# A change to a kernel

A Trainium2 kernel in raw Bass. Each change is traced through the code before it is run; then its result is given, and at the end why.

## The inputs

From the reference program:

~~~python
kernel_name = 'mk_cond_resid_d4_seqx_r4_1d0675'
~~~

The reference program's inputs, by name, type and shape:

~~~text
x: float32 [32, 256, 256]
cond_512: float32 [32, 128]
L0_cond_down_project: float32 [256, 64]
L0_cond_down_gamma: float32 [128, 64]
L0_cond_down_beta: float32 [128, 64]
L0_cond_up_project: float32 [64, 256]
L0_cond_up_gamma: float32 [128, 256]
L0_cond_up_beta: float32 [128, 256]
L1_cond_weight: float32 [256, 256]
L1_cond_bias: float32 [256]
L1_cond_affine_w: float32 [256, 128]
L1_cond_affine_b: float32 [256]
L2_cond_k_aff_w: float32 [256, 128]
L2_cond_k_aff_b: float32 [256]
L2_cond_k_w: float32 [256, 256]
L2_cond_k_b: float32 [256]
L2_cond_o_aff_w: float32 [256, 128]
L2_cond_o_aff_b: float32 [256]
L2_cond_o_w: float32 [256, 256]
L2_cond_o_b: float32 [256]
L3_cond_W_dec: float32 [128, 7710]
L3_cond_b_dec: float32 [7710]
L3_cond_V: float32 [30, 256]
~~~

## The kernel

This version passes the check below. Parts that the changes do not touch are left out, as marked.

~~~python
from contextlib import ExitStack
import numpy as np
import concourse.bass as bass
from concourse import mybir
F32 = mybir.dt.float32
BF16 = mybir.dt.bfloat16
ALU = mybir.AluOpType
ACT = mybir.ActivationFunctionType
AX = mybir.AxisListType
P = 128
C = 2
H, DH = 16, 16
G = 8
NU = 32
CLAMP = 256.0
EPS = 1e-8
PARTS = 3
UNROLL = 4
PER_BANK = 8
PA_STYLE1, PA_STYLEK, PA_DEMOD1, PA_N = 0, 2, 4, 6
PB_STYLEO, PB_DEMODO, PB_ULAST, PB_U = 0, 2, 4, 5
def build(nc, xT, condT, gb_down, gb_up, dproj, uproj, w1T, bias1, aff1T, affb1, wkT, affkT, affbk, kb,
          woT, affoT, affbo, ob, wdec, bdec, bdec_last, vmat, ident, outT):
    B, _, _, S = xT.shape
    D = C * P
    HID = uproj.shape[0]
    K = vmat.shape[0]
    CD = condT.shape[0]
    GAIN = float(np.float32(1.0) / np.sqrt(CD).astype(np.float32))
    SCALE = 1.0 / float(np.sqrt(DH))
    PB_N = PB_U + C * K
    NROW = 2 * HID + 2 * D + D
    R_DG, R_DB, R_UG, R_UB, R_DK = 0, HID, 2 * HID, 2 * HID + D, 2 * HID + 2 * D
    W = C * S
    assert W == 512 and S == 2 * P and D == H * DH
    with ExitStack() as ctx:
        def sb(name, shape, dt=F32):
            return ctx.enter_context(nc.sbuf_tensor(name, shape, dt))
        def psum(name):
            return ctx.enter_context(nc.psum_tensor(name, [P, W], F32))
        def sem(name):
            return ctx.enter_context(nc.semaphore(name))
        rows_dram = nc.dram_tensor("rows_dram", [B, NROW], F32).ap()
        cond = sb("cond", [CD, B])
        dpj, upj = sb("dpj", [P, C, HID]), sb("upj", [HID, D])
        w1s, wks, wos = sb("w1s", [P, C, D]), sb("wks", [P, C, D]), sb("wos", [P, C, D])
        afb = sb("afb", [P, 3, C])
        b1s, obs = sb("b1s", [P, C]), sb("obs", [P, C])
        kbs = sb("kbs", [P, D])
        bds, bdl = sb("bds", [P, C, K]), sb("bdl", [K, 1])
        vms = sb("vms", [K, D])
        idn = sb("idn", [P, P])
        rows = sb("rows", [B, NROW])
        pa_all, pb_all = sb("pa_all", [P, B, PA_N]), sb("pb_all", [P, B, PB_N])
# ... lines 55 to 62 left out
        w1, wk, wo = sb("w1", [P, C, D]), sb("wk", [P, C, D]), sb("wo", [P, C, D])
# ... lines 64 to 67 left out
        kx = sb("kx", [P, 2, W])
        k3 = sb("k3", [P, 2, PARTS, W])
        v3, a3 = sb("v3", [P, PARTS, W]), sb("a3", [P, PARTS, W])
        bk, bv = sb("bk", [P, PARTS * G * W]), sb("bv", [P, PARTS * G * W])
        smax, ssum, sinv = sb("smax", [P, NU]), sb("ssum", [P, NU]), sb("sinv", [P, NU])
        sc, ex, pr = sb("sc", [P, W]), sb("ex", [P, W]), sb("pr", [P, W])
        av, on, ot = sb("av", [P, W]), sb("on", [P, W]), sb("ot", [P, W])
        zz, x3 = sb("zz", [P, W]), sb("x3", [P, W])
        rr = sb("rr", [K, S])
        xo = sb("xo", [P, 2, W])
        at = (D + 1) * K
        wds = bv[:, 0:at]
        afs = [bv[0:CD, at + n * D:at + (n + 1) * D] for n in range(3)]
        at += 3 * D
        gbd, gbu = bv[0:CD, at:at + 2 * HID], bv[0:CD, at + 2 * HID:at + 2 * HID + 2 * D]
        ps_h, ps_f, ps_1, ps_k = (psum(n) for n in ("ps_h", "ps_f", "ps_1", "ps_k"))
        ps_t, ps_o = ps_1, ps_k
        ps_g = ctx.enter_context(nc.psum_tensor("ps_g", [P, NU // PER_BANK, W], F32))
        magnitude = ps_g[:, :, 0:PER_BANK * PARTS * H].rearrange("p b (u m h) -> p m b u h", u=PER_BANK, m=PARTS)
        ld_small = sem("ld_small")
        ld_wdec = sem("ld_wdec")
        rows_out = sem("rows_out")
        x_in = [sem("x_in0"), sem("x_in1")]
        bc_in = [sem("bc_in0"), sem("bc_in1")]
        out_st = [sem("out_st0"), sem("out_st1")]
        bk_in, bv_in = sem("bk_in"), sem("bv_in")
        bv_pool = sem("bv_pool")
        zero_k, zero_v = sem("zero_k"), sem("zero_v")
        su_pe, su_act, su_dve = sem("su_pe"), sem("su_act"), sem("su_dve")
        pa_ready, pb_ready, w1_ready, wo_ready = sem("pa_ready"), sem("pb_ready"), sem("w1_ready"), sem("wo_ready")
        wd_half, wu_half = sem("wd_half"), sem("wu_half")
        wd_ready, wu_ready, wk_ready = sem("wd_ready"), sem("wu_ready"), sem("wk_ready")
        down_done, up_done, l1_done, key_done = sem("down_done"), sem("up_done"), sem("l1_done"), sem("key_done")
        hid_ready, x1_ready, y1_ready, yc_ready, x2_ready = (
            sem("hid_ready"), sem("x1_ready"), sem("y1_ready"), sem("yc_ready"), sem("x2_ready"))
        kx_ready, k0_ready, k1_ready, k3_ready = sem("kx_ready"), sem("k0_ready"), sem("k1_ready"), sem("k3_ready")
        v0_ready, v1_ready, v3_ready = sem("v0_ready"), sem("v1_ready"), sem("v3_ready")
# ... lines 105 to 111 left out
        r_done, rr_ready, l3_done, xo_ready = sem("r_done"), sem("rr_ready"), sem("l3_done"), sem("xo_ready")
        def after(eng, s, b, per=1):
            if isinstance(b, int) and b < 0:
                return
            eng.wait_ge(s, (b + 1) * per if per > 1 else b + 1)
        def pair_count(b, par):
            return (b - par) * 8 + 16
        VALUE_BLOCKS = [(32 * q + 16 * v, 32 * q + 16 * a, a, v) for q in range(4) for v in range(2) for a in range(2)]
        ON_POOL = 5
        def halves(t):
            return t.bitcast(BF16)
        N_SMALL = 21
        SU_STY, SU_STY2, SU_VAR, SU_ROWS, SU_U = 3, 5, 6, 11, 18
        FIRST, LAST = 4, 28
        assert B % UNROLL == 0 and LAST + 3 < B
        def has(b):
            return not isinstance(b, int) or 0 <= b < B
        def steps(eng, step):
            for i in range(-4, FIRST):
                step(i, i % UNROLL)
            with eng.Fori(FIRST, LAST - UNROLL + 1, UNROLL) as i:
                for j in range(UNROLL):
                    step(i + j, j)
            for i in range(LAST, B + 1):
                step(i, i % UNROLL)
        block = ctx.enter_context(nc.Block())
        @block.sync
        def _(sp):
            small = [(cond[:, :], condT), (afs[0], aff1T), (afs[1], affkT), (afs[2], affoT),
                     (afb[:, 0, :], affb1), (afb[:, 1, :], affbk), (afb[:, 2, :], affbo),
                     (w1s[:, :, :], w1T), (wks[:, :, :], wkT), (wos[:, :, :], woT),
                     (gbd, gb_down), (gbu, gb_up),
                     (dpj[:, :, :], dproj), (upj[:, :], uproj), (b1s[:, :], bias1), (obs[:, :], ob),
                     (kbs[:, :], kb.to_broadcast([P, D])), (bds[:, :, :], bdec), (bdl[:, :], bdec_last),
                     (vms[:, :], vmat), (idn[:, :], ident)]
            assert len(small) == N_SMALL
            for dst, src in small:
                sp.dma_start(dst, src).then_inc(ld_small, 16)
            sp.dma_start(wds, wdec).then_inc(ld_wdec, 16)
            sp.dma_start(xin[:, 0, :], xT[0].rearrange("p c s -> p (c s)")).then_inc(x_in[0], 16)
            sp.dma_start(xin[:, 1, :], xT[1].rearrange("p c s -> p (c s)")).then_inc(x_in[1], 16)
            sp.wait_ge(su_dve, SU_ROWS)
            sp.dma_start(rows_dram, rows[:, :]).then_inc(rows_out, 16)
            sp.wait_ge(rows_out, 16)
            for b in range(2):
                sp.dma_start(bc[:, b, :], rows_dram[b:b + 1, :].to_broadcast([P, NROW])).then_inc(bc_in[b], 16)
            def keys_to_diagonal(b, slot):
                after(sp, k3_ready, b)
                after(sp, s_done, b - 1)
                dst = bk[:, :].rearrange("p (w t n) -> p w t n", w=PARTS, t=G)
                for t in range(G):
                    sp.dma_start(dst[16 * t:16 * t + 16, :, t, :], k3[16 * t:16 * t + 16, slot, :, :]).then_inc(bk_in, 16)
            def values_to_diagonal(b):
                after(sp, av_done, b - 1)
                after(sp, v3_ready, b)
                dst = bv[:, :].rearrange("p (w a t n) -> p w a t n", w=PARTS, a=2, t=G)
                src = v3[:, :, :].rearrange("p w (v n) -> p w v n", v=2)
                for to, at, a, v in VALUE_BLOCKS[ON_POOL:]:
                    sp.dma_start(dst[to:to + 16, :, a, to // 16, :], src[at:at + 16, :, v, :]).then_inc(bv_in, 16)
            sp.wait_ge(zero_k, 1)
            keys_to_diagonal(0, 0)
            sp.wait_ge(zero_v, 1)
            values_to_diagonal(0)
            keys_to_diagonal(1, 1)
            with sp.Fori(2, B - 1, 2) as b:
                keys_to_diagonal(b, 0)
                values_to_diagonal(b - 1)
                keys_to_diagonal(b + 1, 1)
                values_to_diagonal(b)
            values_to_diagonal(B - 1)
        @block.tensor
        def _(pe):
            pe.wait_ge(ld_small, 16 * N_SMALL)
            for n in range(3):
                for c in range(C):
                    mm = pe.matmul(ps_h[:, (n * C + c) * B:(n * C + c + 1) * B], afs[n][:, c * P:(c + 1) * P],
                                   cond[:, :], start=True, stop=True, skip_group_check=True)
            mm.then_inc(su_pe, 1)
            pe.matmul(ps_f[0:B, 0:2 * HID], cond[:, :], gbd, start=True, stop=True)
            pe.matmul(ps_1[0:B, :], cond[:, :], gbu, start=True, stop=True).then_inc(su_pe, 1)
            pe.wait_ge(su_act, 1)
            pe.wait_ge(su_dve, SU_STY2)
            for n, sq in ((0, x2[:, 0, :]), (1, x2[:, 1, :])):
                for o in range(C):
# ... lines 196 to 199 left out
            for c in range(C):
                mm = pe.matmul(ps_g[0:B, 0, 0:D], sty2[:, 1, c, :], x3[:, c * D:(c + 1) * D],
                               start=(c == 0), stop=(c == C - 1))
            mm.then_inc(su_pe, 1)
            pe.wait_ge(ld_wdec, 16)
            banks = (ps_g[:, 1, :], ps_g[:, 2, :], ps_g[:, 3, :], ps_h[:, :])
            for c in range(C):
                for k in range(K):
                    bank, at = banks[2 * c + k // 16], (k % 16) * B
                    mm = pe.matmul(bank[:, at:at + B], wds[:, c * P * K + k:c * P * K + k + (P - 1) * K + 1:K],
                                   cond[:, :], start=True, stop=True, skip_group_check=True)
            mm.then_inc(su_pe, 1)
            pe.wait_ge(su_dve, SU_VAR)
            pe.matmul(ps_k[0:K, 0:B], wds[:, D * K:(D + 1) * K], cond[:, :], start=True, stop=True).then_inc(su_pe, 1)
            pe.wait_ge(su_dve, SU_U)
            def last_row(b):
                return min(b, B - 1) if isinstance(b, int) else b
            def down(b, par):
                after(pe, wd_ready, b)
                pe.wait_ge(x_in[par], pair_count(b, par))
                after(pe, hid_ready, b - 1)
                after(pe, rr_ready, b - 5)
                for c in range(C):
                    mm = pe.matmul(ps_h[0:HID, 0:S], wd[:, c, :], xin[:, par, c * S:(c + 1) * S],
                                   start=(c == 0), stop=(c == C - 1))
                mm.then_inc(down_done, 1)
            def up(b):
                after(pe, wu_ready, b)
                after(pe, hid_ready, b)
                after(pe, x1_ready, b - 1)
                after(pe, xo_ready, b - 5)
                for c in range(C):
                    mm = pe.matmul(ps_f[:, c * S:(c + 1) * S], wu[:, c * P:(c + 1) * P], hid[:, :],
                                   start=True, stop=True, skip_group_check=True)
                mm.then_inc(up_done, 1)
            def l1(b):
                after(pe, w1_ready, b)
# ... lines 237 to 239 left out
                for o in range(C):
                    for c in range(C):
                        mm = pe.matmul(ps_1[:, o * S:(o + 1) * S], w1[:, c, o * P:(o + 1) * P],
                                       x1[:, c * S:(c + 1) * S], start=(c == 0), stop=(c == C - 1),
                                       skip_group_check=True)
                mm.then_inc(l1_done, 1)
            def key(b, slot):
                after(pe, wk_ready, b)
                after(pe, x2_ready, b)
                after(pe, kx_ready, b - 1)
                after(pe, z_ready, b - 4)
                for a in range(2):
                    for c in range(C):
                        mm = pe.matmul(ps_k[:, a * D:(a + 1) * D], x2[:, slot, c * S + a * P:c * S + (a + 1) * P],
                                       wk[:, c, :], start=(c == 0), stop=(c == C - 1), skip_group_check=True)
                mm.then_inc(key_done, 1)
            def grouped(g, diag, at, col_step, rows3, row_at, row_step):
                diag, rows3 = halves(diag), halves(rows3)
                for w in range(PARTS):
                    lo = 2 * (w * G * W + at) + 1
                    moving = rows3[:, 0:PARTS - w, 2 * row_at + 1:2 * (row_at + row_step * (H - 1)) + 2:2 * row_step]
                    out = ps_g[:, g // PER_BANK, (g % PER_BANK) * PARTS * H + w * H:(g % PER_BANK + 1) * PARTS * H]
                    mm = pe.matmul(out, diag[:, lo:lo + 2 * col_step * (P - 1) + 1:2 * col_step], moving,
                                   start=(g % PER_BANK == 0 and w == 0), stop=(g % PER_BANK == PER_BANK - 1 and w == PARTS - 1),
                                   skip_group_check=True)
                return mm
            def scores(b, slot):
                after(pe, bk_in, b, 16 * G)
                after(pe, k3_ready, b)
                after(pe, av_ready, b - 2)
                for u in range(NU):
                    mm = grouped(u, bk[:, :], u, NU, k3[:, slot, :, :], u, NU)
                mm.then_inc(s_done, 1)
            def attend(b):
                after(pe, bv_in, b, 16 * (16 - ON_POOL))
# ... lines 275 to 289 left out
            def out_proj(b):
                after(pe, wo_ready, b)
                after(pe, ot_ready, b)
                after(pe, z_ready, b - 1)
                after(pe, kx_ready, last_row(b + 3))
                for o in range(C):
                    for c in range(C):
                        mm = pe.matmul(ps_o[:, o * S:(o + 1) * S], wo[:, c, o * P:(o + 1) * P],
                                       ot[:, c * S:(c + 1) * S], start=(c == 0), stop=(c == C - 1),
                                       skip_group_check=True)
                mm.then_inc(o_done, 1)
# ... lines 301 to 309 left out
            def l3_out(b):
# ... lines 311 to 316 left out
                mm.then_inc(l3_done, 1)
            def step(i, j):
                if has(i + 1):
                    scores(i + 1, (j + 1) % 2)
                if has(i + 3):
                    l1(i + 3)
                if has(i - 1):
                    l3_in(i - 1)
                if has(i):
                    attend(i)
                if has(i + 3):
                    key(i + 3, (j + 3) % UNROLL)
                if has(i - 1):
                    l3_out(i - 1)
                if has(i + 4):
                    down(i + 4, j % 2)
                if has(i):
                    turn(i)
                if has(i + 4):
                    up(i + 4)
                if has(i):
                    out_proj(i)
            steps(pe, step)
        @block.scalar
        def _(act):
            act.wait_ge(ld_small, 16 * N_SMALL)
            act.activation(x2[:, 0, :], w1s[:, :, :].rearrange("p c d -> p (c d)"), ACT.Square)
            act.activation(x2[:, 1, :], wos[:, :, :].rearrange("p c d -> p (c d)"), ACT.Square)
            act.activation(x3[:, :], wks[:, :, :].rearrange("p c d -> p (c d)"), ACT.Square).then_inc(su_act, 1)
            act.wait_ge(su_dve, SU_VAR)
            act.activation(dt1[:, :, :, :], dem[:, :, :, :], ACT.Sqrt)
            act.activation(rk1[:, :], rk0[:, :], ACT.Sqrt).then_inc(su_act, 1)
            act.wait_ge(su_dve, SU_U)
            def load_x(b, par):
                after(act, x1_ready, b - 2)
                act.dma_start(xin[:, par, :], xT[bass.ds(b, 1), :, :, :].rearrange("o p c s -> p (o c s)")).then_inc(x_in[par], 16)
            def load_bc(b, par):
                after(act, wk_ready, b - 2)
                after(act, wd_ready, b - 2)
                after(act, wu_ready, b - 2)
                act.dma_start(bc[:, par, :], rows_dram[bass.ds(b, 1), :].to_broadcast([P, NROW])).then_inc(bc_in[par], 16)
            def store(b, par):
                after(act, xo_ready, b)
                act.dma_start(outT[bass.ds(b, 1), :, :, :].rearrange("o p c s -> p (o c s)"), xo[:, par, :]).then_inc(out_st[par], 16)
            def make_w1(b):
                after(act, wk_ready, b - 1)
                after(act, y1_ready, b - 1)
                act.copy(pa[:, :], pa_all[:, bass.ds(b, 1), :].rearrange("p o n -> p (o n)")).then_inc(pa_ready, 1)
                after(act, pa_ready, b)
                after(act, l1_done, b - 1)
                for c in range(C):
                    ins = act.activation(w1[:, c, :], w1s[:, c, :], ACT.Copy, scale=pa[:, PA_STYLE1 + c:PA_STYLE1 + c + 1])
                ins.then_inc(w1_ready, 1)
            def make_wo(b):
                after(act, r_done, b - 1)
                after(act, rr_ready, b - 1)
                act.copy(pb[:, :], pb_all[:, bass.ds(b, 1), :].rearrange("p o n -> p (o n)")).then_inc(pb_ready, 1)
                after(act, pb_ready, b)
                after(act, o_done, b - 1)
                for c in range(C):
                    ins = act.activation(wo[:, c, :], wos[:, c, :], ACT.Copy, scale=pb[:, PB_STYLEO + c:PB_STYLEO + c + 1])
                ins.then_inc(wo_ready, 1)
            def relu(b):
                after(act, down_done, b)
                after(act, up_done, b - 1)
                act.activation(hid[:, :], ps_h[0:HID, 0:S], ACT.Relu).then_inc(hid_ready, 1)
            def y(b):
                after(act, l1_done, b)
# ... lines 385 to 389 left out
                ins.then_inc(y1_ready, 1)
            def least(out, done, ready, b):
                after(act, done, b)
                act.copy(out[:, :].rearrange("p (b u h) -> p b u h", b=NU // PER_BANK, u=PER_BANK),
                         magnitude[:, PARTS - 1]).then_inc(ready, 1)
            def least_scores(b):
                after(act, ex_ready, b - 1)
                least(sc, s_done, slo_ready, b)
            def least_attended(b):
                after(act, on_ready, b - 1)
                least(av, av_done, alo_ready, b)
# ... lines 401 to 405 left out
            def take_turned(b):
                after(act, t_done, b)
                after(act, o_done, b - 1)
                act.copy(ot[:, :], ps_t[:, :]).then_inc(ot_ready, 1)
# ... lines 410 to 416 left out
            def r(b):
                after(act, r_done, b)
                after(act, l3_done, b - 1)
                act.activation(rr[:, :], ps_h[0:K, 0:S], ACT.Identity, bias=pb[0:K, PB_ULAST:PB_ULAST + 1]).then_inc(rr_ready, 1)
            def step(i, j):
                if has(i + 4) and (not isinstance(i, int) or i + 4 >= 2):
                    load_x(i + 4, j % 2)
                    load_bc(i + 4, j % 2)
                if has(i - 1):
                    z(i - 1)
                if has(i + 1):
                    least_scores(i + 1)
                if has(i + 3):
                    y(i + 3)
                if has(i - 1):
                    r(i - 1)
                if has(i + 1):
                    exp(i + 1)
                if has(i):
                    make_wo(i)
                if has(i + 4):
                    make_w1(i + 4)
                if has(i):
                    least_attended(i)
                if has(i + 4):
                    relu(i + 4)
                if has(i):
                    take_turned(i)
                if has(i - 1):
                    store(i - 1, (j + 1) % 2)
            steps(act, step)
            for par in range(2):
                act.wait_ge(out_st[par], 16 * B // 2)
        @block.gpsimd
        def _(pool):
            pool.memset(bk[:, :], 0.0).then_inc(zero_k, 1)
            pool.wait_ge(su_pe, 5)
            pool.memset(bv[:, :], 0.0).then_inc(zero_v, 1)
            def v_parts(b):
                after(pool, v0_ready, b)
                pool.tensor_tensor(v3[:, 1, :], v3[:, 0, :], halves(v3[:, 0, :])[:, 1::2], ALU.subtract).then_inc(v1_ready, 1)
                after(pool, v1_ready, b)
                pool.tensor_tensor(v3[:, 2, :], v3[:, 1, :], halves(v3[:, 1, :])[:, 1::2], ALU.subtract).then_inc(v3_ready, 1)
            def some_values_to_diagonal(b):
                pool.wait_ge(zero_v, 1)
                after(pool, v3_ready, b)
                after(pool, av_done, b - 1)
                dst = bv[:, :].rearrange("p (w a t n) -> p w a t n", w=PARTS, a=2, t=G)
                src = v3[:, :, :].rearrange("p w (v n) -> p w v n", v=2)
                for to, at, a, v in VALUE_BLOCKS[0:ON_POOL]:
                    pool.dma_start(dst[to:to + 16, :, a, to // 16, :], src[at:at + 16, :, v, :]).then_inc(bv_pool, 16)
            def make_x2(b, slot):
                after(pool, yc_ready, b)
                after(pool, x1_ready, b)
                after(pool, x3_ready, b - UNROLL)
                after(pool, key_done, b - UNROLL)
                pool.tensor_tensor(x2[:, slot, :], x1[:, :], yc[:, :], ALU.add).then_inc(x2_ready, 1)
            def probs(b):
                after(pool, inv_ready, b)
                after(pool, ex_ready, b)
                after(pool, a0_ready, b - 1)
                pool.tensor_tensor(pr[:, :].rearrange("p (u j) -> p u j", j=H), ex[:, :].rearrange("p (u j) -> p u j", j=H),
                                   sinv[:, :].unsqueeze(2).to_broadcast([P, NU, H]), ALU.mult).then_inc(pr_ready, 1)
            def make_x3(b, slot):
                after(pool, z_ready, b)
                after(pool, x2_ready, b)
                after(pool, r_done, b - 1)
                after(pool, xo_ready, b - 1)
                pool.tensor_tensor(x3[:, :], x2[:, slot, :], zz[:, :], ALU.add).then_inc(x3_ready, 1)
            def step(i, j):
                if has(i - 1):
                    make_x3(i - 1, (j - 1) % UNROLL)
                if has(i + 3):
                    make_x2(i + 3, (j + 3) % UNROLL)
                if has(i + 1):
                    v_parts(i + 1)
                    probs(i + 1)
                    some_values_to_diagonal(i + 1)
            steps(pool, step)
        @block.vector
        def _(dve):
            count = [0]
            def setup(ins):
                count[0] += 1
                ins.then_inc(su_dve, 1)
                dve.wait_ge(su_dve, count[0])
            dve.wait_ge(su_pe, 1)
            styles = ps_h[:, 0:3 * C * B].rearrange("p (n c b) -> p n c b", n=3, c=C)
            for n in range(3):
                for c in range(C):
                    ins = dve.tensor_scalar(sty[:, n, c, :], styles[:, n, c, :], GAIN if n == 0 else 1.0,
# ... lines 508 to 515 left out
            dve.tensor_copy(pb_all[:, :, PB_STYLEO:PB_STYLEO + 2].rearrange("p b c -> p c b"), sty[:, 2, :, :])
            dve.wait_ge(su_pe, 3)
            dve.tensor_scalar(rk0[:, :], ps_g[0:B, 0, 0:D], EPS, None, ALU.add)
            setup(dve.tensor_scalar(dem[:, :, :, :].rearrange("p n c b -> p (n c b)"), ps_k[:, 0:2 * C * B], EPS, None, ALU.add))
# ... lines 520 to 535 left out
                setup(ins)
            dve.tensor_copy(pa_all[:, :, PA_DEMOD1:PA_DEMOD1 + 2].rearrange("p b c -> p c b"), dem[:, 0, :, :])
            dve.tensor_copy(pb_all[:, :, PB_DEMODO:PB_DEMODO + 2].rearrange("p b c -> p c b"), dem[:, 1, :, :])
            dve.wait_ge(su_pe, 4)
            banks = (ps_g[:, 1, :], ps_g[:, 2, :], ps_g[:, 3, :], ps_h[:, :])
            for c in range(C):
                for half in range(2):
                    k0, k1 = 16 * half, min(K, 16 * half + 16)
                    src = banks[2 * c + half][:, 0:(k1 - k0) * B].rearrange("p (k b) -> p k b", b=B)
                    dst = pb_all[:, :, PB_U + c * K + k0:PB_U + c * K + k1].rearrange("p b k -> p k b")
                    dve.tensor_tensor(dst, src, bds[:, c, k0:k1].unsqueeze(2).to_broadcast([P, k1 - k0, B]), ALU.add)
            setup(dve.memset(pb_all[:, :, PB_ULAST:PB_ULAST + 1], 0.0))
            dve.wait_ge(su_pe, 5)
            setup(dve.tensor_scalar(pb_all[0:K, :, PB_ULAST], ps_k[0:K, 0:B], bdl[:, 0:1], None, ALU.add))
            assert count[0] == SU_U
            def make_weights(b, par):
                dve.wait_ge(bc_in[par], pair_count(b, par))
                row = bc[:, par, :]
                after(dve, down_done, b - 1)
                both = [P, C, HID]
                dve.tensor_tensor(wd[:, :, :], dpj[:, :, :], row[:, R_DG:R_DG + HID].unsqueeze(1).to_broadcast(both),
                                  ALU.mult).then_inc(wd_half, 1)
                after(dve, up_done, b - 1)
                dve.tensor_tensor(wu[:, :], upj[:, :], row[0:HID, R_UG:R_UG + D], ALU.mult).then_inc(wu_half, 1)
                after(dve, wd_half, b)
                dve.tensor_tensor(wd[:, :, :], wd[:, :, :], row[:, R_DB:R_DB + HID].unsqueeze(1).to_broadcast(both),
                                  ALU.add).then_inc(wd_ready, 1)
                after(dve, wu_half, b)
                dve.tensor_tensor(wu[:, :], wu[:, :], row[0:HID, R_UB:R_UB + D], ALU.add).then_inc(wu_ready, 1)
            def make_wk(b, par):
                after(dve, pa_ready, b)
# ... lines 567 to 571 left out
            def make_x1(b, par):
                after(dve, up_done, b)
                after(dve, l1_done, b - 1)
                after(dve, x2_ready, b - 1)
                dve.scalar_tensor_tensor(out=x1[:, :], in0=xin[:, par, :], scalar=2.0, in1=ps_f[:, :],
                                         op0=ALU.mult, op1=ALU.add).then_inc(x1_ready, 1)
            def clip(b):
                after(dve, y1_ready, b)
                after(dve, x2_ready, b - 1)
                dve.tensor_scalar(yc[:, :], y1[:, :], -CLAMP, CLAMP, ALU.max, ALU.min).then_inc(yc_ready, 1)
            def take_keys(b, slot):
                after(dve, key_done, b)
                after(dve, v0_ready, b - 2)
                dve.tensor_tensor(kx[:, slot, :].rearrange("p (a n) -> p a n", a=2), ps_k[:, :].rearrange("p (a n) -> p a n", a=2),
                                  kbs[:, :].unsqueeze(1).to_broadcast([P, 2, D]), ALU.add).then_inc(kx_ready, 1)
            def keys(b, slot):
                after(dve, kx_ready, b)
                after(dve, s_done, b - 2)
                parts = k3[:, slot, :, :]
                dve.transpose(parts[:, 0, :], kx[:, slot, :].rearrange("p (a h d) -> p h a d", a=2, h=H)).then_inc(k0_ready, 1)
                after(dve, k0_ready, b)
                dve.tensor_tensor(parts[:, 1, :], parts[:, 0, :], halves(parts[:, 0, :])[:, 1::2], ALU.subtract).then_inc(k1_ready, 1)
                after(dve, k1_ready, b)
                dve.tensor_tensor(parts[:, 2, :], parts[:, 1, :], halves(parts[:, 1, :])[:, 1::2], ALU.subtract).then_inc(k3_ready, 1)
            def turn_values(b, slot):
                after(dve, kx_ready, b)
                after(dve, bv_in, b - 1, 16 * (16 - ON_POOL))
                after(dve, bv_pool, b - 1, 16 * ON_POOL)
                dve.transpose(v3[:, 0, :].rearrange("p (v d g) -> p d v g", v=2, d=DH),
                              kx[:, slot, :].rearrange("p (a j d) -> p d a j", a=2, j=H)).then_inc(v0_ready, 1)
            def add_magnitudes(out, lo_ready, mid_ready, ready, b):
                out = out[:, :].rearrange("p (b u h) -> p b u h", b=NU // PER_BANK, u=PER_BANK)
                after(dve, lo_ready, b)
                dve.tensor_tensor(out, magnitude[:, 1], out, ALU.add).then_inc(mid_ready, 1)
                after(dve, mid_ready, b)
                dve.tensor_tensor(out, magnitude[:, 0], out, ALU.add).then_inc(ready, 1)
# ... lines 608 to 620 left out
            def prob_parts(b):
                after(dve, pr_ready, b)
                after(dve, av_done, b - 1)
                dve.transpose(a3[:, 0, :], pr[:, :].rearrange("p (v g j) -> p g v j", v=2, j=H)).then_inc(a0_ready, 1)
                after(dve, a0_ready, b)
                dve.tensor_tensor(a3[:, 1, :], a3[:, 0, :], halves(a3[:, 0, :])[:, 1::2], ALU.subtract).then_inc(a1_ready, 1)
                after(dve, a1_ready, b)
                dve.tensor_tensor(a3[:, 2, :], a3[:, 1, :], halves(a3[:, 1, :])[:, 1::2], ALU.subtract).then_inc(a3_ready, 1)
            def turn_attended(b):
                after(dve, av_ready, b)
                after(dve, t_done, b - 1)
                dve.transpose(on[:, :].rearrange("p (v h d) -> p h v d", v=2, h=H),
                              av[:, :].rearrange("p (g a h) -> p h a g", a=2, h=H)).then_inc(on_ready, 1)
            def make_out(b, par):
                after(dve, l3_done, b)
                after(dve, x3_ready, b)
                if not isinstance(b, int) or b >= 2:
                    dve.wait_ge(out_st[par], (b - par) * 8)
                dve.tensor_tensor(xo[:, par, :], x3[:, :], ps_f[:, :], ALU.add).then_inc(xo_ready, 1)
            def step(i, j):
                if has(i + 3):
                    make_wk(i + 3, (j + 1) % 2)
                if has(i + 1):
                    softmax_shift(i + 1)
                if has(i + 3):
                    clip(i + 3)
                if has(i + 1):
                    softmax_sum(i + 1)
                    turn_values(i + 1, (j + 1) % 2)
                if has(i + 4):
                    make_weights(i + 4, j % 2)
                if has(i):
                    add_magnitudes(av, alo_ready, amid_ready, av_ready, i)
                if has(i + 3):
                    take_keys(i + 3, (j + 1) % 2)
                if has(i):
                    turn_attended(i)
                if has(i - 1):
                    make_out(i - 1, (j + 1) % 2)
                if has(i + 3):
                    keys(i + 3, (j + 1) % 2)
                if has(i + 4):
                    make_x1(i + 4, j % 2)
                if has(i + 1):
                    prob_parts(i + 1)
            steps(dve, step)
def kernel(x, cond_512, L0_cond_down_project, L0_cond_down_gamma, L0_cond_down_beta, L0_cond_up_project,
           L0_cond_up_gamma, L0_cond_up_beta, L1_cond_weight, L1_cond_bias, L1_cond_affine_w, L1_cond_affine_b,
           L2_cond_k_aff_w, L2_cond_k_aff_b, L2_cond_k_w, L2_cond_k_b, L2_cond_o_aff_w, L2_cond_o_aff_b,
           L2_cond_o_w, L2_cond_o_b, L3_cond_W_dec, L3_cond_b_dec, L3_cond_V):
    import numpy as _np
    import concourse.bacc as _bacc
    from concourse import mybir as _mybir
    from concourse.bass_utils import run_bass_kernel_spmd as _run
    B, S, D = x.shape
    K = L3_cond_V.shape[0]
    def chunks(w):
        w = _np.asarray(w)
        return w.reshape(D // 128, 128, -1).transpose(1, 0, 2)
    def column(v):
        return _np.asarray(v).reshape(D // 128, 128).T
    arrays = {
        "xT": _np.asarray(x).transpose(0, 2, 1).reshape(B, D // 128, 128, S).transpose(0, 2, 1, 3),
        "condT": _np.asarray(cond_512).T,
        "gb_down": _np.concatenate([_np.asarray(L0_cond_down_gamma), _np.asarray(L0_cond_down_beta)], 1),
        "gb_up": _np.concatenate([_np.asarray(L0_cond_up_gamma), _np.asarray(L0_cond_up_beta)], 1),
        "dproj": chunks(L0_cond_down_project),
        "uproj": _np.asarray(L0_cond_up_project),
        "w1T": chunks(_np.asarray(L1_cond_weight).T),
        "bias1": column(L1_cond_bias),
        "aff1T": _np.asarray(L1_cond_affine_w).T,
        "affb1": column(L1_cond_affine_b),
        "wkT": chunks(_np.asarray(L2_cond_k_w).T),
        "affkT": _np.asarray(L2_cond_k_aff_w).T,
        "affbk": column(L2_cond_k_aff_b),
        "kb": _np.asarray(L2_cond_k_b).reshape(1, D),
        "woT": chunks(_np.asarray(L2_cond_o_w).T),
        "affoT": _np.asarray(L2_cond_o_aff_w).T,
        "affbo": column(L2_cond_o_aff_b),
        "ob": column(L2_cond_o_b),
        "wdec": _np.asarray(L3_cond_W_dec),
        "bdec": chunks(_np.asarray(L3_cond_b_dec)[:D * K].reshape(D, K)),
        "bdec_last": _np.asarray(L3_cond_b_dec)[D * K:].reshape(K, 1),
        "vmat": _np.asarray(L3_cond_V),
        "ident": _np.eye(128, dtype=_np.float32),
    }
    arrays = {n: _np.ascontiguousarray(a) for n, a in arrays.items()}
    nc = _bacc.Bacc("TRN2", target_bir_lowering=False, num_devices=1)
    args = [nc.dram_tensor(n, a.shape, _mybir.dt.from_np(a.dtype), kind="ExternalInput").ap() for n, a in arrays.items()]
    args.append(nc.dram_tensor("outT", arrays["xT"].shape, _mybir.dt.float32, kind="ExternalOutput").ap())
    build(nc, *args)
    r = _run(nc, [arrays], core_ids=[0])
    out = _np.asarray(r.results[0]["outT"])
    return out.transpose(0, 2, 1, 3).reshape(B, D, S).transpose(0, 2, 1)
~~~

## The check

Each version is built for the chip and then run in the instruction-level simulator with its race detector on. The run must end, and the outputs must be finite and agree with the reference within bounds. A version can fail by a data race, a semaphore race, a deadlock, NaN or inf, wrong values, a read of memory that it has not written, or a refusal by the build. The simulator fills memory that was never written with NaN and refuses most reads of bytes that still belong to an earlier tile.

## Change 1, to the kernel above

~~~diff
--- before.py
+++ after.py
@@ -15,12 +15,12 @@
 CLAMP = 256.0
 EPS = 1e-8
 PARTS = 3
+BIAS_ROWS = 32 * PARTS
 UNROLL = 4
 PER_BANK = 8
 PA_STYLE1, PA_STYLEK, PA_DEMOD1, PA_N = 0, 2, 4, 6
 PB_STYLEO, PB_DEMODO, PB_ULAST, PB_U = 0, 2, 4, 5
-def build(nc, xT, condT, gb_down, gb_up, dproj, uproj, w1T, bias1, aff1T, affb1, wkT, affkT, affbk, kb,
-          woT, affoT, affbo, ob, wdec, bdec, bdec_last, vmat, ident, outT):
+def build(nc, xT, condT, from_cond, w3T, columns, dproj, uproj, kb, wdec, bdec, bdec_last, vmat, ident, outT):
     B, _, _, S = xT.shape
     D = C * P
     HID = uproj.shape[0]
@@ -43,10 +43,12 @@
         rows_dram = nc.dram_tensor("rows_dram", [B, NROW], F32).ap()
         cond = sb("cond", [CD, B])
         dpj, upj = sb("dpj", [P, C, HID]), sb("upj", [HID, D])
-        w1s, wks, wos = sb("w1s", [P, C, D]), sb("wks", [P, C, D]), sb("wos", [P, C, D])
-        afb = sb("afb", [P, 3, C])
-        b1s, obs = sb("b1s", [P, C]), sb("obs", [P, C])
-        kbs = sb("kbs", [P, D])
+        w3s = sb("w3s", [P, 3, C, D])
+        w1s, wks, wos = (w3s[:, n] for n in range(3))
+        cols = sb("cols", [P, 5, C])
+        afb, b1s, obs = cols[:, 0:3], cols[:, 3], cols[:, 4]
+        kb3 = sb("kb3", [BIAS_ROWS, D])
+        pick = sb("pick", [BIAS_ROWS, P], BF16)
         bds, bdl = sb("bds", [P, C, K]), sb("bdl", [K, 1])
         vms = sb("vms", [K, D])
         idn = sb("idn", [P, P])
@@ -77,14 +79,14 @@
         xo = sb("xo", [P, 2, W])
         at = (D + 1) * K
         wds = bv[:, 0:at]
-        afs = [bv[0:CD, at + n * D:at + (n + 1) * D] for n in range(3)]
-        at += 3 * D
-        gbd, gbu = bv[0:CD, at:at + 2 * HID], bv[0:CD, at + 2 * HID:at + 2 * HID + 2 * D]
+        fcs = bv[0:CD, at:at + 5 * D + 2 * HID]
+        afs = [fcs[:, n * D:(n + 1) * D] for n in range(3)]
+        gbd, gbu = fcs[:, 3 * D:3 * D + 2 * HID], fcs[:, 3 * D + 2 * HID:]
         ps_h, ps_f, ps_1, ps_k = (psum(n) for n in ("ps_h", "ps_f", "ps_1", "ps_k"))
         ps_t, ps_o = ps_1, ps_k
         ps_g = ctx.enter_context(nc.psum_tensor("ps_g", [P, NU // PER_BANK, W], F32))
         magnitude = ps_g[:, :, 0:PER_BANK * PARTS * H].rearrange("p b (u m h) -> p m b u h", u=PER_BANK, m=PARTS)
-        ld_small = sem("ld_small")
+        ld_cond, ld_w3, ld_small = sem("ld_cond"), sem("ld_w3"), sem("ld_small")
         ld_wdec = sem("ld_wdec")
         rows_out = sem("rows_out")
         x_in = [sem("x_in0"), sem("x_in1")]
@@ -92,8 +94,9 @@
         out_st = [sem("out_st0"), sem("out_st1")]
         bk_in, bv_in = sem("bk_in"), sem("bv_in")
         bv_pool = sem("bv_pool")
-        zero_k, zero_v = sem("zero_k"), sem("zero_v")
+        zero_k, zero_v, pick_ready = sem("zero_k"), sem("zero_v"), sem("pick_ready")
         su_pe, su_act, su_dve = sem("su_pe"), sem("su_act"), sem("su_dve")
+        dec_done, dec_out, kb_ready = sem("dec_done"), sem("dec_out"), sem("kb_ready")
         pa_ready, pb_ready, w1_ready, wo_ready = sem("pa_ready"), sem("pb_ready"), sem("w1_ready"), sem("wo_ready")
         wd_half, wu_half = sem("wd_half"), sem("wu_half")
         wd_ready, wu_ready, wk_ready = sem("wd_ready"), sem("wu_ready"), sem("wk_ready")
@@ -120,14 +123,19 @@
         ON_POOL = 5
         def halves(t):
             return t.bitcast(BF16)
-        N_SMALL = 21
-        SU_STY, SU_STY2, SU_VAR, SU_ROWS, SU_U = 3, 5, 6, 11, 18
+        N_SMALL = 7
+        SU_STY, SU_STY2, SU_VAR, SU_ROWS, SU_PARAMS = 3, 5, 6, 11, 19
         FIRST, LAST = 4, 28
         assert B % UNROLL == 0 and LAST + 3 < B
+        DECODER_PARTS = {-3: (0, 1), -2: (2, 3)}
+        def decoder_at(part, k):
+            return (part // 2) * P * K + (part % 2) * (K // 2) + k
         def has(b):
             return not isinstance(b, int) or 0 <= b < B
-        def steps(eng, step):
+        def steps(eng, step, early=None):
             for i in range(-4, FIRST):
+                if early is not None:
+                    early(i)
                 step(i, i % UNROLL)
             with eng.Fori(FIRST, LAST - UNROLL + 1, UNROLL) as i:
                 for j in range(UNROLL):
@@ -137,13 +145,12 @@
         block = ctx.enter_context(nc.Block())
         @block.sync
         def _(sp):
-            small = [(cond[:, :], condT), (afs[0], aff1T), (afs[1], affkT), (afs[2], affoT),
-                     (afb[:, 0, :], affb1), (afb[:, 1, :], affbk), (afb[:, 2, :], affbo),
-                     (w1s[:, :, :], w1T), (wks[:, :, :], wkT), (wos[:, :, :], woT),
-                     (gbd, gb_down), (gbu, gb_up),
-                     (dpj[:, :, :], dproj), (upj[:, :], uproj), (b1s[:, :], bias1), (obs[:, :], ob),
-                     (kbs[:, :], kb.to_broadcast([P, D])), (bds[:, :, :], bdec), (bdl[:, :], bdec_last),
-                     (vms[:, :], vmat), (idn[:, :], ident)]
+            sp.dma_start(cond[:, :], condT).then_inc(ld_cond, 16)
+            sp.dma_start(fcs, from_cond).then_inc(ld_cond, 16)
+            sp.dma_start(cols[:, :, :], columns).then_inc(ld_cond, 16)
+            sp.dma_start(w3s[:, :, :, :], w3T).then_inc(ld_w3, 16)
+            small = [(dpj[:, :, :], dproj), (upj[:, :], uproj), (kb3[:, :], kb.to_broadcast([BIAS_ROWS, D])),
+                     (bds[:, :, :], bdec), (bdl[:, :], bdec_last), (vms[:, :], vmat), (idn[:, :], ident)]
             assert len(small) == N_SMALL
             for dst, src in small:
                 sp.dma_start(dst, src).then_inc(ld_small, 16)
@@ -170,7 +177,7 @@
                     sp.dma_start(dst[to:to + 16, :, a, to // 16, :], src[at:at + 16, :, v, :]).then_inc(bv_in, 16)
             sp.wait_ge(zero_k, 1)
             keys_to_diagonal(0, 0)
-            sp.wait_ge(zero_v, 1)
+            sp.wait_ge(zero_v, 3)
             values_to_diagonal(0)
             keys_to_diagonal(1, 1)
             with sp.Fori(2, B - 1, 2) as b:
@@ -181,7 +188,7 @@
             values_to_diagonal(B - 1)
         @block.tensor
         def _(pe):
-            pe.wait_ge(ld_small, 16 * N_SMALL)
+            pe.wait_ge(ld_cond, 16 * 3)
             for n in range(3):
                 for c in range(C):
                     mm = pe.matmul(ps_h[:, (n * C + c) * B:(n * C + c + 1) * B], afs[n][:, c * P:(c + 1) * P],
@@ -201,17 +208,25 @@
                 mm = pe.matmul(ps_g[0:B, 0, 0:D], sty2[:, 1, c, :], x3[:, c * D:(c + 1) * D],
                                start=(c == 0), stop=(c == C - 1))
             mm.then_inc(su_pe, 1)
+            pe.wait_ge(ld_small, 16 * N_SMALL)
             pe.wait_ge(ld_wdec, 16)
-            banks = (ps_g[:, 1, :], ps_g[:, 2, :], ps_g[:, 3, :], ps_h[:, :])
-            for c in range(C):
-                for k in range(K):
-                    bank, at = banks[2 * c + k // 16], (k % 16) * B
-                    mm = pe.matmul(bank[:, at:at + B], wds[:, c * P * K + k:c * P * K + k + (P - 1) * K + 1:K],
-                                   cond[:, :], start=True, stop=True, skip_group_check=True)
-            mm.then_inc(su_pe, 1)
             pe.wait_ge(su_dve, SU_VAR)
             pe.matmul(ps_k[0:K, 0:B], wds[:, D * K:(D + 1) * K], cond[:, :], start=True, stop=True).then_inc(su_pe, 1)
-            pe.wait_ge(su_dve, SU_U)
+            pe.wait_ge(su_dve, SU_PARAMS)
+            def decoder(part):
+                for k in range(K // 2):
+                    mm = pe.matmul(ps_g[:, part, k * B:(k + 1) * B],
+                                   wds[:, decoder_at(part, k):decoder_at(part, k) + (P - 1) * K + 1:K],
+                                   cond[:, :], start=True, stop=True, skip_group_check=True)
+                mm.then_inc(dec_done, 1)
+            def early(i):
+                for part in DECODER_PARTS.get(i, ()):
+                    decoder(part)
+                if i == -3:
+                    pe.wait_ge(kb_ready, 1)
+                    pe.wait_ge(pick_ready, 1 + PARTS)
+                if i == -1:
+                    pe.wait_ge(dec_out, 4)
             def last_row(b):
                 return min(b, B - 1) if isinstance(b, int) else b
             def down(b, par):
@@ -249,9 +264,11 @@
                 after(pe, kx_ready, b - 1)
                 after(pe, z_ready, b - 4)
                 for a in range(2):
+                    pe.matmul(ps_k[:, a * D:(a + 1) * D], pick[:, :], halves(kb3[:, :])[:, 1::2],
+                              start=True, stop=False, skip_group_check=True)
                     for c in range(C):
                         mm = pe.matmul(ps_k[:, a * D:(a + 1) * D], x2[:, slot, c * S + a * P:c * S + (a + 1) * P],
-                                       wk[:, c, :], start=(c == 0), stop=(c == C - 1), skip_group_check=True)
+                                       wk[:, c, :], start=False, stop=(c == C - 1), skip_group_check=True)
                 mm.then_inc(key_done, 1)
             def grouped(g, diag, at, col_step, rows3, row_at, row_step):
                 diag, rows3 = halves(diag), halves(rows3)
@@ -336,17 +353,17 @@
                     up(i + 4)
                 if has(i):
                     out_proj(i)
-            steps(pe, step)
+            steps(pe, step, early)
         @block.scalar
         def _(act):
-            act.wait_ge(ld_small, 16 * N_SMALL)
+            act.wait_ge(ld_w3, 16)
             act.activation(x2[:, 0, :], w1s[:, :, :].rearrange("p c d -> p (c d)"), ACT.Square)
             act.activation(x2[:, 1, :], wos[:, :, :].rearrange("p c d -> p (c d)"), ACT.Square)
             act.activation(x3[:, :], wks[:, :, :].rearrange("p c d -> p (c d)"), ACT.Square).then_inc(su_act, 1)
             act.wait_ge(su_dve, SU_VAR)
             act.activation(dt1[:, :, :, :], dem[:, :, :, :], ACT.Sqrt)
             act.activation(rk1[:, :], rk0[:, :], ACT.Sqrt).then_inc(su_act, 1)
-            act.wait_ge(su_dve, SU_U)
+            act.wait_ge(su_dve, SU_PARAMS)
             def load_x(b, par):
                 after(act, x1_ready, b - 2)
                 act.dma_start(xin[:, par, :], xT[bass.ds(b, 1), :, :, :].rearrange("o p c s -> p (o c s)")).then_inc(x_in[par], 16)
@@ -376,6 +393,10 @@
                 for c in range(C):
                     ins = act.activation(wo[:, c, :], wos[:, c, :], ACT.Copy, scale=pb[:, PB_STYLEO + c:PB_STYLEO + c + 1])
                 ins.then_inc(wo_ready, 1)
+            def take_keys(b, slot):
+                after(act, key_done, b)
+                after(act, v0_ready, b - 2)
+                act.copy(kx[:, slot, :], ps_k[:, :]).then_inc(kx_ready, 1)
             def relu(b):
                 after(act, down_done, b)
                 after(act, up_done, b - 1)
@@ -438,27 +459,42 @@
                     make_w1(i + 4)
                 if has(i):
                     least_attended(i)
+                if has(i + 3):
+                    take_keys(i + 3, (j + 1) % 2)
                 if has(i + 4):
                     relu(i + 4)
                 if has(i):
                     take_turned(i)
                 if has(i - 1):
                     store(i - 1, (j + 1) % 2)
-            steps(act, step)
+            def early(i):
+                if i == 0:
+                    act.wait_ge(dec_out, 4)
+            steps(act, step, early)
             for par in range(2):
                 act.wait_ge(out_st[par], 16 * B // 2)
         @block.gpsimd
         def _(pool):
             pool.memset(bk[:, :], 0.0).then_inc(zero_k, 1)
-            pool.wait_ge(su_pe, 5)
-            pool.memset(bv[:, :], 0.0).then_inc(zero_v, 1)
+            pool.memset(pick[:, :], 0.0).then_inc(pick_ready, 1)
+            for n in range(PARTS):
+                pool.wait_ge(pick_ready, n + 1)
+                pool.memset(pick[32 * n:32 * n + 1, :], 1.0).then_inc(pick_ready, 1)
+            pool.wait_ge(pick_ready, 1 + PARTS)
+            at = (D + 1) * K
+            pool.wait_ge(su_pe, 3)
+            pool.memset(bv[:, at:], 0.0).then_inc(zero_v, 1)
+            def early(i):
+                if i == -1:
+                    pool.wait_ge(dec_done, 4)
+                    pool.memset(bv[:, 0:at // 2], 0.0).then_inc(zero_v, 1)
             def v_parts(b):
                 after(pool, v0_ready, b)
                 pool.tensor_tensor(v3[:, 1, :], v3[:, 0, :], halves(v3[:, 0, :])[:, 1::2], ALU.subtract).then_inc(v1_ready, 1)
                 after(pool, v1_ready, b)
                 pool.tensor_tensor(v3[:, 2, :], v3[:, 1, :], halves(v3[:, 1, :])[:, 1::2], ALU.subtract).then_inc(v3_ready, 1)
             def some_values_to_diagonal(b):
-                pool.wait_ge(zero_v, 1)
+                pool.wait_ge(zero_v, 3)
                 after(pool, v3_ready, b)
                 after(pool, av_done, b - 1)
                 dst = bv[:, :].rearrange("p (w a t n) -> p w a t n", w=PARTS, a=2, t=G)
@@ -492,7 +528,7 @@
                     v_parts(i + 1)
                     probs(i + 1)
                     some_values_to_diagonal(i + 1)
-            steps(pool, step)
+            steps(pool, step, early)
         @block.vector
         def _(dve):
             count = [0]
@@ -501,6 +537,7 @@
                 ins.then_inc(su_dve, 1)
                 dve.wait_ge(su_dve, count[0])
             dve.wait_ge(su_pe, 1)
+            dve.wait_ge(ld_cond, 16 * 3)
             styles = ps_h[:, 0:3 * C * B].rearrange("p (n c b) -> p n c b", n=3, c=C)
             for n in range(3):
                 for c in range(C):
@@ -536,18 +573,28 @@
                 setup(ins)
             dve.tensor_copy(pa_all[:, :, PA_DEMOD1:PA_DEMOD1 + 2].rearrange("p b c -> p c b"), dem[:, 0, :, :])
             dve.tensor_copy(pb_all[:, :, PB_DEMODO:PB_DEMODO + 2].rearrange("p b c -> p c b"), dem[:, 1, :, :])
+            setup(dve.memset(pb_all[:, :, PB_ULAST:PB_ULAST + 1], 0.0))
+            dve.wait_ge(ld_small, 16 * N_SMALL)
             dve.wait_ge(su_pe, 4)
-            banks = (ps_g[:, 1, :], ps_g[:, 2, :], ps_g[:, 3, :], ps_h[:, :])
-            for c in range(C):
-                for half in range(2):
-                    k0, k1 = 16 * half, min(K, 16 * half + 16)
-                    src = banks[2 * c + half][:, 0:(k1 - k0) * B].rearrange("p (k b) -> p k b", b=B)
-                    dst = pb_all[:, :, PB_U + c * K + k0:PB_U + c * K + k1].rearrange("p b k -> p k b")
-                    dve.tensor_tensor(dst, src, bds[:, c, k0:k1].unsqueeze(2).to_broadcast([P, k1 - k0, B]), ALU.add)
-            setup(dve.memset(pb_all[:, :, PB_ULAST:PB_ULAST + 1], 0.0))
-            dve.wait_ge(su_pe, 5)
             setup(dve.tensor_scalar(pb_all[0:K, :, PB_ULAST], ps_k[0:K, 0:B], bdl[:, 0:1], None, ALU.add))
-            assert count[0] == SU_U
+            assert count[0] == SU_PARAMS - 1
+            low, least = kb3[32:64, :], kb3[64:96, :]
+            setup(dve.tensor_tensor(least, least, halves(least)[:, 1::2], ALU.subtract))
+            assert count[0] == SU_PARAMS
+            dve.tensor_tensor(low, low, halves(low)[:, 1::2], ALU.subtract)
+            dve.tensor_tensor(least, least, halves(least)[:, 1::2], ALU.subtract).then_inc(kb_ready, 1)
+            def decoder_out(part):
+                dve.wait_ge(dec_done, part + 1)
+                c, k0, k1 = part // 2, (part % 2) * (K // 2), (part % 2 + 1) * (K // 2)
+                dve.tensor_tensor(pb_all[:, :, PB_U + c * K + k0:PB_U + c * K + k1].rearrange("p b k -> p k b"),
+                                  ps_g[:, part, 0:K // 2 * B].rearrange("p (k b) -> p k b", b=B),
+                                  bds[:, c, k0:k1].unsqueeze(2).to_broadcast([P, K // 2, B]), ALU.add).then_inc(dec_out, 1)
+            def early(i):
+                for part in DECODER_PARTS.get(i, ()):
+                    decoder_out(part)
+                if i == -1:
+                    at = (D + 1) * K
+                    dve.memset(bv[:, at // 2:at], 0.0).then_inc(zero_v, 1)
             def make_weights(b, par):
                 dve.wait_ge(bc_in[par], pair_count(b, par))
                 row = bc[:, par, :]
@@ -579,11 +626,6 @@
                 after(dve, y1_ready, b)
                 after(dve, x2_ready, b - 1)
                 dve.tensor_scalar(yc[:, :], y1[:, :], -CLAMP, CLAMP, ALU.max, ALU.min).then_inc(yc_ready, 1)
-            def take_keys(b, slot):
-                after(dve, key_done, b)
-                after(dve, v0_ready, b - 2)
-                dve.tensor_tensor(kx[:, slot, :].rearrange("p (a n) -> p a n", a=2), ps_k[:, :].rearrange("p (a n) -> p a n", a=2),
-                                  kbs[:, :].unsqueeze(1).to_broadcast([P, 2, D]), ALU.add).then_inc(kx_ready, 1)
             def keys(b, slot):
                 after(dve, kx_ready, b)
                 after(dve, s_done, b - 2)
@@ -651,8 +693,6 @@
                     make_weights(i + 4, j % 2)
                 if has(i):
                     add_magnitudes(av, alo_ready, amid_ready, av_ready, i)
-                if has(i + 3):
-                    take_keys(i + 3, (j + 1) % 2)
                 if has(i):
                     turn_attended(i)
                 if has(i - 1):
@@ -663,7 +703,7 @@
                     make_x1(i + 4, j % 2)
                 if has(i + 1):
                     prob_parts(i + 1)
-            steps(dve, step)
+            steps(dve, step, early)
 def kernel(x, cond_512, L0_cond_down_project, L0_cond_down_gamma, L0_cond_down_beta, L0_cond_up_project,
            L0_cond_up_gamma, L0_cond_up_beta, L1_cond_weight, L1_cond_bias, L1_cond_affine_w, L1_cond_affine_b,
            L2_cond_k_aff_w, L2_cond_k_aff_b, L2_cond_k_w, L2_cond_k_b, L2_cond_o_aff_w, L2_cond_o_aff_b,
@@ -682,22 +722,16 @@
     arrays = {
         "xT": _np.asarray(x).transpose(0, 2, 1).reshape(B, D // 128, 128, S).transpose(0, 2, 1, 3),
         "condT": _np.asarray(cond_512).T,
-        "gb_down": _np.concatenate([_np.asarray(L0_cond_down_gamma), _np.asarray(L0_cond_down_beta)], 1),
-        "gb_up": _np.concatenate([_np.asarray(L0_cond_up_gamma), _np.asarray(L0_cond_up_beta)], 1),
+        "from_cond": _np.concatenate([_np.asarray(L1_cond_affine_w).T, _np.asarray(L2_cond_k_aff_w).T,
+                                      _np.asarray(L2_cond_o_aff_w).T, _np.asarray(L0_cond_down_gamma),
+                                      _np.asarray(L0_cond_down_beta), _np.asarray(L0_cond_up_gamma),
+                                      _np.asarray(L0_cond_up_beta)], 1),
+        "w3T": _np.stack([chunks(_np.asarray(w).T) for w in (L1_cond_weight, L2_cond_k_w, L2_cond_o_w)], 1),
+        "columns": _np.stack([column(v) for v in (L1_cond_affine_b, L2_cond_k_aff_b, L2_cond_o_aff_b,
+                                                  L1_cond_bias, L2_cond_o_b)], 1),
         "dproj": chunks(L0_cond_down_project),
         "uproj": _np.asarray(L0_cond_up_project),
-        "w1T": chunks(_np.asarray(L1_cond_weight).T),
-        "bias1": column(L1_cond_bias),
-        "aff1T": _np.asarray(L1_cond_affine_w).T,
-        "affb1": column(L1_cond_affine_b),
-        "wkT": chunks(_np.asarray(L2_cond_k_w).T),
-        "affkT": _np.asarray(L2_cond_k_aff_w).T,
-        "affbk": column(L2_cond_k_aff_b),
         "kb": _np.asarray(L2_cond_k_b).reshape(1, D),
-        "woT": chunks(_np.asarray(L2_cond_o_w).T),
-        "affoT": _np.asarray(L2_cond_o_aff_w).T,
-        "affbo": column(L2_cond_o_aff_b),
-        "ob": column(L2_cond_o_b),
         "wdec": _np.asarray(L3_cond_W_dec),
         "bdec": chunks(_np.asarray(L3_cond_b_dec)[:D * K].reshape(D, K)),
         "bdec_last": _np.asarray(L3_cond_b_dec)[D * K:].reshape(K, 1),
~~~

### Trace

1. Hunks, in the diff's order.
 - `BIAS_ROWS` = 96, and `build` takes packed `from_cond`, `w3T`, `columns`.
 - `w3s` and `cols` replace seven tensors. `kb3` [96, D] and `pick` [96, 128] bf16 replace `kbs`.
 - `fcs` packs the conditioning weights in `bv`.
 - New semaphores: `ld_cond`, `ld_w3`, `pick_ready`, `dec_done`, `dec_out`, `kb_ready`.
 - `N_SMALL` is 7 and `SU_PARAMS` is 19; `DECODER_PARTS` and an `early` hook in `steps` appear.
 - SP loads are regrouped, and `zero_v` is awaited at 3.
 - PE: decoder matmuls move into steps -3 and -2 on `ps_g` banks 0..3; `key` opens each half with a bias matmul.
 - ACT: `take_keys` arrives from DVE; waits change.
 - Pool: `pick` memsets and a split `bv` clearing.
 - DVE: `kb3` is split into parts, `decoder_out` is added, half of `bv` is cleared, `take_keys` goes.
 - Host: arrays are packed.

2. Do host layouts match? `from_cond` is three D blocks, two HID, two D: 5D+2HID, the width of `fcs`. `gbd` starts at 3D with 2HID columns, and `gbu` takes the last 2D. `w3T` is stacked in order L1, k, o on axis 1, giving [128, 3, C, D], and `w1s, wks, wos` unpack in that order. `columns` holds three affine biases, then L1 bias, then o bias, as `afb, b1s, obs`. All agree.

3. Who has loaded each operand before its reader? PE begins with `pe.wait_ge(ld_cond, 16 * 3)`, the total of three DMAs, so a partial count cannot satisfy it. ACT waits `ld_w3` before squaring. DVE waits `ld_cond` at its start, and `ld_small` at 112 before `bdl`, `kb3`, `bds`, `dpj`, `upj`. PE waits `ld_small` before `vms` and `idn`. ACT's `b1s` and `obs` follow `act.wait_ge(su_dve, SU_PARAMS)`, reached by DVE after its `ld_cond` wait. DVE's `wks` is covered through `su_act` 1, then PE, then `su_pe` 3. Some setup lines are left out and are not guessed at.

4. Does the setup count still hold? The old code reached 18 with the PB_ULAST memset and the last-row add. Both remain, so 18 equals `SU_PARAMS - 1`; the first `least` subtraction makes 19. On `su_pe`, the removed decoder increment turns the last-row product from 5 into 4, and DVE waits 4. The last row overwrites `ps_k` after `SU_VAR`, which is the setup that read `dem` from `ps_k`.

5. Is the three-part bias right? All 96 rows of `kb3` hold kb. Row 0 contributes its upper half, h0. `low` becomes kb-h0, whose upper half is h1. `least` is reduced twice, first to kb-h0 and then to kb-h0-h1. The Trainium skill's VectorE page says a same-engine read after write is not safe without a wait; the first `least` update is in `setup`, which waits, and the second follows. Each operation is in place element by element, with both inputs in one quadrant. `kb_ready` rides on the last op, later on DVE than `low`.

6. Is `pick` fully written and ordered? A whole memset brings `pick_ready` to 1, then rows 0, 32 and 64 follow, each behind its wait, ending at 4. PE waits `1 + PARTS` = 4. Rows with zero weight multiply finite `kb3` values. The start partitions 0, 32, 64 are legal.

7. Does the opening bias matmul disturb accumulation? For a=0, `start=True` clears the bits of the `ps_k` bank, writes columns 0..255, and two x2·wk products add with `start=False`. For a=1 the clear covers the whole bank; by the Trainium skill's PSUM page it clears bits, not data, and group a=0 is complete. The contents therefore remain x2·wk plus kb.

8. Are decoder banks free? `decoder(0)` writes `ps_g` bank 0, last read by DVE for `rk0`; PE has passed `SU_PARAMS` by then. Parts 0 and 1 run at i=-3, 2 and 3 at -2. DVE waits `part + 1` and reads only that bank while PE may write another. The first `scores(0)` comes at i=-1, after `pe.wait_ge(dec_out, 4)`. Columns per part are K//2·B; the old banks held 16·B, so up to K=32 it fits. Offsets `(part // 2) * P * K + (part % 2) * (K // 2) + k` reproduce the old c and k for an even K. An odd K would leave a column out, but K is 30 here: `L3_cond_V` is [30, 256].

9. Does ACT read `pb_all` too soon? `make_wo(0)` occurs at i=0, after ACT's `early(0)` waits `dec_out` 4. `make_w1` reads `pa_all`, complete before `SU_PARAMS`.

10. Is `bv` cleared before its readers finish? `bv[:, at:]` is cleared after `su_pe` 3, while `fcs` is last read at `su_pe` 2. Pool clears 0..at//2 after `dec_done` 4. DVE clears at//2..at at i=-1 having waited `dec_done` 4 at i=-2; the last-row product precedes those matmuls on PE, and MATMULs complete in program order. The ranges are disjoint. SP and Pool wait `zero_v` at 3, the total, so the order of the increments is immaterial.

11. Does ACT `take_keys(b)` overwrite a live `kx` slot? It waits `v0_ready` for b-2. `turn_values(b-2)` runs two DVE steps after `keys(b-2)`, so both readers of the slot are behind it. Slot `(j+1)%2` is unchanged. Next `key` and `out_proj` still wait `kx_ready`, so the PSUM read is bracketed.

12. Can the new ACT order block? At middle i=10, ACT does `least_attended(10)`, `take_keys(13)`, `relu(14)`, `take_turned(10)`. PE does attend(10), key(13), l3_out(9), down(14), turn(10), up(14), out_proj(10). key(13) needs `x2_ready` 13 from y(13), clip and make_x2, all ahead of take_keys, and `kx_ready` 12 from the step before. take_keys(13) needs `v0_ready` 11, which DVE issues earlier in step 10, before add_magnitudes(10). DVE keys(13) then follows; relu needs down(14), after key. No cycle appears on printed waits.

13. First and last trips: at i=-3 PE waits `kb_ready`, given in DVE setup before its steps, then key(0), take_keys(0), relu(1). Pool's `early(-1)` needs `dec_done` 4 from PE's -2, which PE reaches without Pool's -1. At i=30, `has(33)` is false for B=32, so take_keys stops, and `out_proj` waits `last_row`.

14. Weighing: no fault was found. The riskiest access is ACT's write of `kx[:, slot, :]`, closed by `after(act, v0_ready, b - 2)`; next is the reuse of `ps_g`, closed by `pe.wait_ge(dec_out, 4)`. The residue is the omitted lines. The forecast is that it passes.

Verdict before the run: it passes the check (chance of passing: 85 in 100).

### Result

The version passed the check.

## Why change 1 passed

A near version failed with a data race:

~~~text
RaceCondition: Serialization hazard (Pool instruction with Q7 core 0 writing SBUF partitions 64-79 then Pool instruction with Q7 core 4 writing SBUF partitions 64-79): the earlier instruction is Pool instruction #9 and engine Pool is only synchronized with Pool instructions through #8 when the current instruction issues; two Q7 cores both reading, or both writing, the same 16 SBUF partitions at the same time can corrupt data and hang the Pool engine (seen on trn2 hardware). Make the Pool engine wait for the earlier instruction's completion before it issues the current one.
Earlier instruction:
[cut]
~~~

From that version to this one:

~~~diff
--- before.py
+++ after.py
@@ -481,4 +481,5 @@
                 pool.wait_ge(pick_ready, n + 1)
                 pool.memset(pick[32 * n:32 * n + 1, :], 1.0).then_inc(pick_ready, 1)
+            pool.wait_ge(pick_ready, 1 + PARTS)
             at = (D + 1) * K
             pool.wait_ge(su_pe, 3)
~~~

The easiest place to break is the change of start partition on Pool. The loop ends with `pool.memset(pick[32 * n:32 * n + 1, :], 1.0)` at n = 2, which starts at partition 64, so Q7 core 0 writes that row. The next Pool compute instruction, `pool.memset(bv[:, at:], 0.0)`, starts at partition 0, so core 4 writes partitions 64 to 79.

The tensors differ, but the rule in the message concerns two cores both writing the same 16 partitions at once. The Trainium skill's GPSIMD page adds that consecutive Pool instructions are not a barrier between cores.

`pool.wait_ge(pick_ready, 1 + PARTS)` keeps it right: 4 is reached only after the row-64 memset completes. Inside the loop the last wait is for 3, which covers the memsets up to row 32 but not row 64. `pool.wait_ge(su_pe, 3)` does not help: PE reaches that count without waiting for `pick_ready`, since its `pick_ready` wait comes later, in `early`.

The near version differs by this one wait. Its message names core 0 then core 4 on partitions 64-79, with Pool synchronized only through #8 when #9 is outstanding. Core 0 on partitions 64-79 means a start at partition 64, and the row-64 memset is the only Pool compute instruction in the printed block that starts there; the `bv` clearing is the next one after it. The hazard is real on trn2; this kernel on a chip was not run.

The trace in hindsight. The forecast was right, but the trace did not reach the real risk. Step 6 counted `pick_ready` to 4 and credited only PE's wait for that final count. It did not mention Pool's own wait before the `bv` memset, and step 10 checked that memset only against other accesses to `bv`. Steps 7, 8, 10 and 11 closed other risks on printed lines.

False words: step 1, "replace seven tensors": `w3s` and `cols` replace six (`w1s`, `wks`, `wos`, `afb`, `b1s`, `obs`). Also step 1, "half of `bv` is cleared" by DVE: `bv[:, at // 2:at]` is half of the decoder weights' range `wds`, not half of `bv`. Step 13, "At i=30, has(33) is false for B=32, so take_keys stops": it already stops at i=29, where `has(32)` is false.

Steps 3 and 12 leaned in part on left-out lines.

To carry over. When a change adds a Pool compute instruction starting at a nonzero partition, check for a wait for its completion, or an explicit drain, on Pool before the next Pool instruction with a different start partition reads the same 16 partitions that it reads, or writes the same 16 partitions that it writes, even in another tensor.
